# A change to a kernel

A Trainium2 kernel in raw Bass. Each change is traced through the code before it is run; then its result is given, and at the end why.

## The inputs

From the reference program:

~~~python
kernel_name = 'mk_perceiver_d2_seqx_r4_8350c2'
~~~

The reference program's inputs, by name, type and shape:

~~~text
x: float32 [32, 32, 256]
ctx_1024: float32 [32, 257, 256]
itok_BxS_8_8191: int32 [32, 32]
itok_BxS2_1_8191: int32 [32, 257]
mask_BxSxS2_if1: int32 [32, 32, 257]
L0_xattn_W_q: float32 [256, 256]
L0_xattn_W_k: float32 [256, 256]
L0_xattn_W_v: float32 [256, 256]
L0_xattn_W_o: float32 [256, 256]
L0_attn_w_qkv: float32 [256, 768]
L0_attn_b_qkv: float32 [768]
L0_attn_w_out: float32 [256, 256]
L0_attn_b_out: float32 [256]
L0_ffn_w_gate: float32 [768, 256]
L0_ffn_w_up: float32 [768, 256]
L0_ffn_w_down: float32 [256, 768]
L1_xattn_edge_index: int32 [2, 16]
L1_xattn_Wq: float32 [256, 256]
L1_xattn_bq: float32 [256]
L1_xattn_Wk: float32 [256, 256]
L1_xattn_bk: float32 [256]
L1_xattn_Wv: float32 [256, 256]
L1_xattn_bv: float32 [256]
L1_attn_lt_w_in: float32 [768, 256]
L1_attn_lt_b_in: float32 [768]
L1_attn_lt_w_out: float32 [256, 256]
L1_attn_lt_b_out: float32 [256]
L1_attn_st_w_in: float32 [768, 256]
L1_attn_st_b_in: float32 [768]
L1_attn_st_w_out: float32 [256, 256]
L1_attn_st_b_out: float32 [256]
L1_attn_protos: float32 [8, 256]
L1_attn_fus_w: float32 [256, 512]
L1_attn_fus_b: float32 [256]
L1_ffn_router_weight: float32 [256, 8]
L1_ffn_w1: float32 [8, 256, 704]
L1_ffn_w2: float32 [8, 352, 256]
~~~

## The kernel

This version passes the check below. Parts that the changes do not touch are left out, as marked.

~~~python
from contextlib import ExitStack
import math
import numpy as np
import concourse.bass as bass
from concourse import mybir
F32 = mybir.dt.float32
I32 = mybir.dt.int32
I16 = mybir.dt.int16
BF16 = mybir.dt.bfloat16
ALU = mybir.AluOpType
ACT = mybir.ActivationFunctionType
AX = mybir.AxisListType
NB, SQ, D, SK = 32, 32, 256, 257
NH, DH = 16, 16
P = 128
NT = NB * SQ // P
BT = P // SQ
KT = D // P
NG = NH // 4
FF = 768
FT = FF // P
QB = 32
NE, FE = 8, 352
FCH = [(0, 128), (128, 128), (256, 96)]
T_ALL = NT * P
MB = (2 * T_ALL - NE) // P + NE
XR = D + NE
# ... lines 28 to 35 stand in the diff
E_END = 514
NBLK = 3 * KT * FF // QB
IN_LATE = ("square", "inverse", "num", "prob", "pT", "kbd")
RATIO_OWN = 8100
IN_WN = ("pT", "prob", "o_own", "o", "oT0", "oT1", "yT")
SPLIT = NT - 2
def at_least(eng, sem, value):
    if isinstance(value, int) and value <= 0:
        return
    eng.wait_ge(sem, value)
def alone(eng, sem):
    eng.sem_inc(sem, 1)
class Steps:
    def __init__(self, sem):
        self.sem, self.base, self.n = sem, 0, 0
    def enter(self, i, first, per):
        self.start, self.per, self.first = self.base + self.n, per, first
# ... lines 53 to 56 left out
    def done(self, ins):
# ... lines 58 to 62 left out
    def link(self, eng, ins):
        eng.wait_ge(self.sem, self.done(ins))
class Uses:
    def __init__(self, order):
        self.index, self.first = {}, {}
        for n, (kind, t, b) in enumerate(order):
# ... lines 69 to 74 left out
    def __init__(self, tensor, at=0):
        self.tensor, self.at = tensor, at
# ... lines 77 to 89 left out
def build(nc, a, out):
    with ExitStack() as ctx:
        def sb(name, shape, dt=F32, where=ctx):
            return where.enter_context(nc.sbuf_tensor(name, shape, dt))
        def sem(name):
            return ctx.enter_context(nc.semaphore(name))
        psum = ctx.enter_context(nc.psum_tensor("psum", [P, 8, 512], F32))
        bank = [psum[:, i, :] for i in range(8)]
        cst = sb("cst", [P, C_END])
# ... lines 99 to 120 left out
        def attentions(block):
            ratio.append(distance_attention(nc, block, a, sb, first_own, given_back, gone, first_sem, second_sem, psum, bank, c, cst, x, w, loaded, x_loaded, wn, Region(late),
# ... lines 123 to 129 left out
        def ffn_and_context(block):
            cx.append(ContextTiles(lambda name, shape: sb(name, shape, F32, till_context), sem))
            segment.append(SegmentAttention(nc, Region(wn[:].rearrange("p n q -> p (n q)")), Region(shared),
                                            lambda name: stage_sem("sg_" + name), psum, bank, c, x, w, loaded))
            quantised_ffn(nc, block, given_back, a, lambda name, shape, dt=F32: sb(name, shape, dt, till_context), second_sem, bank, c, x, w, loaded,
# ... lines 135 to 139 left out
        def segments_and_experts(block):
            experts(nc, block, a, sb, Region(shared, segment[0].kept_end), stage_sem, bank, c, x, w, loaded, segment[0], tiles[0], given_back,
                    out)
        ratio, cx, segment, tiles, first_own, second_own = [], [], [], [], [], []
# ... lines 144 to 149 left out
class Consts:
    def __init__(self, cst):
        self.ident = cst[:, C_ID:C_ID + P]
        self.headq = cst[:, C_HEADQ:C_HEADQ + P]
        self.head = cst[:, C_HEAD:C_HEAD + 4]
        self.row = cst[:, C_ROW:C_ROW + 4]
        self.eq = cst[:, C_EQ:C_EQ + SQ]
        self.causal = cst[:, C_CAUSAL:C_CAUSAL + SQ]
        self.slope = cst[:, C_SLOPE:C_SLOPE + NG]
# ... lines 159 to 168 stand in the diff
        self.turned = [sb(f"near_turned{i}", [P, BT, KT, SK]) for i in range(2)]
        self.rows = [sb(f"near_rows{i}", [P, BT, 2, D]) for i in range(2)]
# ... lines 171 to 175 left out
        self.cst = sb("ex_cst", [P, E_END])
        self.cst_loaded, self.w1_loaded, self.w2_loaded, self.zeros_set = ready
        cst = self.cst
# ... lines 179 to 198 left out
def distance_attention(nc, block, a, sb_, own_sems, given_back, gone, sem, ratio_sem, psum, bank, c, cst, x, w, loaded, x_loaded, wn, late, early):
    with ExitStack() as own:
        def sb(name, shape, dt=F32):
            return sb_(name, shape, dt, own)
        PER = NBLK // (BT * (NT - 2))
        N = NT * BT
# ... lines 205 to 209 left out
        ctxT = [sb(f"ctxT{b}", [P, KT, SK]) for b in range(BT)]
        msk = [sb(f"msk{b}", [P, SK], I32) for b in range(BT)]
        kpos = [sb(f"kpos{b}", [P, SK], I32) for b in range(BT)]
        dist = [sb(f"dist{i}", [P, SK]) for i in range(2)]
        shut = sb("shut", [P, SK])
        bias = [sb(f"bias{i}", [P, NG, SK]) for i in range(2)]
        kT = [sb(f"kT{i}", [P, KT, SK]) for i in range(2)]
# ... lines 217 to 234 stand in the diff
        w_loaded = {name: sem("xa_loaded_" + name) for name in GROUPS["xattn"]}
# ... lines 236 to 247 stand in the diff
        last_ready, rden_ready, oT_ready = sem("last_ready"), sem("rden_ready"), sem("oT_ready")
        uses = {}
        for kind in [("xT", 0), ("q", 0), ("vl", 0)]:
            uses[kind] = len(uses) + 1
        for t in range(NT + 1):
            for kind in [("xT", t + 1), ("q", t + 1)]:
                if t + 1 < NT:
                    uses[kind] = len(uses) + 1
# ... lines 256 to 261 stand in the diff
        @block.sync
        def _(sp):
            sp.dma_start(x[:, 0, :], a["x"][:, 0, :]).then_inc(first_loaded, 16)
            sp.dma_start(cst[:], a["cst"]).then_inc(cst_loaded, 16)
# ... lines 266 to 272 stand in the diff
                    .then_inc(ctx_loaded[b], 16)
                sp.dma_start(msk[b][:], a["mask"][n].unsqueeze(0).broadcast_to([4, SQ, SK])) \
# ... lines 275 to 287 left out
        def _(act):
# ... lines 289 to 297 left out
            def xT_copy(t):
# ... lines 299 to 347 stand in the diff
        @block.tensor
        def _(pe):
            pe.wait_ge(cst_loaded, 16)
            def turn_x(t):
                pe.wait_ge(xn_ready, t + 1)
                pe.wait_ge(misc_done, uses["xT", t] - 1)
                for k in range(KT):
                    ins = nc.tensor.transpose(misc[:, P * k:P * k + P], xn[:, P * k:P * k + P], c.ident)
                ins.then_inc(misc_full, 1)
            def queries(t):
                pe.wait_ge(misc_done, uses["q", t] - 1)
                for m in range(KT):
                    for k in range(KT):
                        ins = nc.tensor.matmul(misc[:, P * m:P * m + P], w["xa_q"][:, k, P * m:P * m + P],
                                               xT[:, k, :], start=(m == 0 and k == 0),
# ... lines 363 to 416 stand in the diff
                pe.wait_ge(misc_done, uses["spread", t] - 1)
# ... lines 418 to 428 stand in the diff
                pe.wait_ge(misc_done, uses["out", t] - 1)
                for k in range(KT):
                    ins = nc.tensor.matmul(misc[:, 0:D], oT[:, k, :], w["xa_o"][:, k, :],
                                           start=(k == 0), stop=(k == KT - 1))
                ins.then_inc(misc_full, 1)
            def last_values():
                pe.wait_ge(last_loaded, 16)
                pe.wait_ge(misc_done, uses["vl", 0] - 1)
                for m in range(KT):
                    for k in range(KT):
                        ins = nc.tensor.matmul(misc[:, NB * m:NB * m + NB], w["xa_v"][:, k, P * m:P * m + P],
                                               last_T[:, k, :], start=(m == 0 and k == 0), stop=True,
                                               skip_group_check=True)
                ins.then_inc(misc_full, 1)
            turn_x(0)
            pe.wait_ge(w_loaded["xa_k"], 16)
# ... lines 445 to 448 left out
            queries(0)
            pe.wait_ge(w_loaded["xa_v"], 16)
# ... lines 451 to 488 stand in the diff
            pe.wait_ge(misc_done, uses["out", NT - 1])
# ... lines 490 to 493 left out
        def _(dve):
# ... lines 495 to 503 left out
            def distances(n):
                b = n % BT
                dve.wait_ge(ctx_loaded[b], 48 * (n // BT + 1))
                at_least(dve, bias_ready, 4 * (n - 2) + 4)
                st.done(nc.vector.tensor_scalar(dist[n % 2][:], kpos[b][:], qposf[:, n:n + 1], None, ALU.subtract))
                st.link(dve, nc.vector.tensor_scalar(shut[:], msk[b][:], 0.0, -BIG, ALU.is_equal, ALU.mult))
                nc.vector.scalar_tensor_tensor(dist[n % 2][:], shut[:], BIG, dist[n % 2][:], ALU.mult, ALU.add) \
                    .then_inc(dist_ready, 1)
            def rows_max(n):
                b = n % BT
                dve.wait_ge(bias_ready, 4 * n + 4)
# ... lines 515 to 541 stand in the diff
                    at_least(dve, misc_full, uses["spread", t - 2] if t > 1 else 0)
                nc.vector.tensor_tensor(
                    last_own[t % 2][:, :, b, :], prob[n % 2][:, :, SK - 1:SK].broadcast_to([P, NG, SQ]),
                    c.eq.unsqueeze(1).broadcast_to([P, NG, SQ]), ALU.mult).then_inc(last_ready, 1)
            def denominators(t):
                dve.wait_ge(p_ready, 4 * BT * (t + 1))
                at_least(dve, misc_full, uses["spread", t - 1] if t > 0 else 0)
                st.link(dve, nc.vector.tensor_scalar(rden[:], esum[t % 2][:], 1.0, None, ALU.add))
                st.link(dve, nc.vector.reciprocal(rden[:], rden[:]))
# ... lines 551 to 582 stand in the diff
                dve.sem_inc(oT_ready, 1)
            def add_output(t):
                dve.wait_ge(misc_full, uses["out", t])
                nc.vector.tensor_tensor(x[:, t, :], misc[:, 0:D], x[:, t, :], ALU.add).then_inc(misc_done, 1)
# ... lines 587 to 602 left out
            for n in range(N + 3):
                t, b = n // BT, n % BT
# ... lines 605 to 615 stand in the diff
                    distances(n + 1)
# ... lines 617 to 641 left out
        def _(pool):
# ... lines 643 to 645 left out
            def root(t):
                pool.wait_ge(var_ready, t + 1)
                nc.gpsimd.tensor_tensor(rstd[:], veps[:], c.half[:, 0:1], ALU.pow).then_inc(rstd_ready, 1)
            def biases(n):
                pool.wait_ge(dist_ready, n + 1)
# ... lines 651 to 691 left out
        ins = nc.tensor.transpose(dst[:, P * k:P * k + P], src[:, P * k:P * k + P], c.ident)
# ... lines 693 to 702 left out
        ins = nc.tensor.matmul(dst[:, 0:D], lhs_T[:, k, :], weight[:, k, :], start=(k == 0), stop=(k == n - 1))
    return ins
def spread_heads(eng, kbd, kT, head):
    src = kT[:].rearrange("p (b k) -> p b k", b=BT)
# ... lines 707 to 714 left out
def per_batch(nc, dst, left, right, col, first):
    for m in range(KT):
        for b in range(BT):
            for f in range(2):
                lo, at = 64 * f, col + P * m
# ... lines 720 to 728 left out
def weigh_values(nc, dst, pT, vbd, c):
    for i in range(NG):
        for pair in range(2):
            for two in range(2):
                rows, n = slice(64 * pair, 64 * pair + 64), 4 * i + 2 * two
                ins = nc.tensor.matmul(
# ... lines 735 to 737 left out
                    skip_group_check=True)
# ... lines 739 to 745 left out
        own, at = slice(SQ * h, SQ * h + SQ), DH * (h % 2)
        ins = nc.vector.tensor_tensor(
            o[own, :].rearrange("p (b i d) -> p i b d", b=BT, i=NG),
            shares(src)[own, :, :, at:at + DH],
            rden[own, :].rearrange("p (i b) -> p i b", b=BT).unsqueeze(3).broadcast_to([SQ, NG, BT, DH]), ALU.mult)
# ... lines 751 to 754 left out
def slots(eng, step, steps=None, per=None):
# ... lines 756 to 768 left out
class RatioAttention:
    def __init__(self, nc, sb, sem, psum, bank, c, x, w, loaded):
# ... lines 771 to 775 left out
        kT = sb("kT", [P, KT, P])
        kbd, k2bd = ([sb(f"{name}{i}", [P, KT, BT, 4, SQ]) for i in range(2)] for name in ("kbd", "k2bd"))
        v, vbd = sb("v", [P, D]), [sb(f"vbd{i}", [P, 2 * NG, 2, 33]) for i in range(2)]
        square, inverse, num, prob, pT = ([sb(f"{name}{i}", [P, NH, SQ]) for i in range(2)]
                                          for name in ("square", "inverse", "num", "prob", "pT"))
        mx, sums, rden = sb("mx", [P, NH]), sb("sums", [P, NG * BT]), sb("rden", [P, NG * BT])
# ... lines 782 to 784 left out
        st = Steps(sem("dve_steps"))
# ... lines 786 to 791 left out
        v_full, v_done, vbd_ready = sem("v_full"), sem("v_done"), sem("vbd_ready")
        s_full, s_read, inverse_ready = sem("s_full"), sem("s_read"), sem("inverse_ready")
        den_ready, ratio_ready, masked_ready = sem("den_ready"), sem("ratio_ready"), sem("masked_ready")
        sub_ready, p_ready, pT_ready = sem("sub_ready"), sem("p_ready"), sem("pT_ready")
# ... lines 796 to 800 left out
        def root(pool, n):
            pool.wait_ge(var_ready, n + 1)
            nc.gpsimd.tensor_tensor(rstd[n % 2][:], veps[n % 2][:], c.half[:, 0:1], ALU.pow).then_inc(rstd_ready, 1)
# ... lines 804 to 812 left out
        def pool_step(pool, u):
# ... lines 814 to 816 left out
            if there(u):
                pool.wait_ge(v_done, u + 1)
# ... lines 819 to 827 left out
            if there(u + 1):
# ... lines 829 to 831 left out
                for i, half in enumerate(HALVES):
                    pool.wait_ge(inverse_ready, 2 * n + i + 1)
                    nc.gpsimd.tensor_tensor(num[n % 2][:, half, :], square[n % 2][:, half, :],
                                            inverse[n % 2][:, half, :], ALU.mult).then_inc(ratio_ready, 1)
# ... lines 836 to 839 left out
        def act_own(act, n):
# ... lines 841 to 843 left out
            for h in range(4):
                mine, at = slice(SQ * h, SQ * h + SQ), DH * (h % 2)
# ... lines 846 to 854 left out
        def act_output(act, n):
            act.wait_ge(y_full, n + 1)
            nc.scalar.copy(x[:, n, :], y_bank[:, 0:D]).then_inc(y_done, 1)
        def act_exp(act, u):
            act.wait_ge(sub_ready, u + 1)
            at_least(act, pT_ready, u - 1)
            nc.scalar.activation(prob[u % 2][:], num[u % 2][:], ACT.Exp).then_inc(p_ready, 1)
# ... lines 862 to 907 left out
        def pe_start(pe):
            pe.wait_ge(loaded["ratio"], 16 * len(GROUPS["ratio"]))
            pe.wait_ge(consts_set, 1)
            for k in range(KT):
                ins = nc.tensor.matmul(qk_bank[:, 0:D], wide[:, k, :], w["ra_o"][:, k, :], start=(k == 0),
                                       stop=(k == KT - 1))
            ins.then_inc(row_full, 1)
# ... lines 915 to 1018 left out
        self.pool_start, self.pe_start, self.dve_start, self.dve_row = pool_start, pe_start, dve_start, dve_row
# ... lines 1020 to 1022 left out
        self.xT_done, self.qk_done, self.v_done, self.s_read, self.o_full = xT_done, qk_done, v_done, s_read, o_full
        self.y_done = y_done
def quantised_ffn(nc, block, given_back, a, sb_, sem, bank, c, x, w, loaded, wn, cx, ratio, shared, segment):
    def sb(name, shape, dt=F32):
        return sb_("ff_" + name, shape, dt)
# ... lines 1028 to 1037 left out
    RING = [bank[i] for i in (4, 5, 6, 0, 1)]
    sig = xn[:].rearrange("p (i t) d -> p i (t d)", i=2)
    X, G, U, H, O = range(5)
    peak, top, most = sb("peak", [P, 5, 2 * FT]), sb("top", [P, 5]), sb("most", [1, 5])
    scale, inv, share = sb("scale", [P, 5]), sb("inv", [P, 5]), sb("share", [P, 5])
# ... lines 1043 to 1048 left out
    st = Steps(fsem("dve_steps"))
# ... lines 1050 to 1062 left out
    shared.at = max(shared.at, segment.ahead)
# ... lines 1064 to 1071 left out
    def turned(copy, n):
        src = RING[n % len(RING)].rearrange("p (j o) -> p j o", j=4)
        if n < 6:
            dst = (w_gate_T, w_up_T)[n // 3]
            return copy(dst[:].rearrange("p k (o q) -> p (k o) q", q=P)[:, 4 * (n % 3):4 * (n % 3) + 4, :], src)
        i = n - 6
        return copy(w_down_T[:].rearrange("p f (o q) -> p (f o) q", q=P)[:, 4 * i:4 * i + 4, :], src)
# ... lines 1079 to 1097 left out
        for i, at in enumerate((slice(0, FIRST), slice(FIRST, NT))):
# ... lines 1099 to 1191 left out
        for done in (ratio.xT_done, ratio.qk_done, ratio.v_done, ratio.s_read):
# ... lines 1193 to 1412 left out
        ctxT, rows = cx.turned + far[0], cx.rows + far[1]
# ... lines 1414 to 1417 left out
        mx, nb = sb("mx", [P, 1]), [sb(f"nb{i}", [P, 1]) for i in range(2)]
        prob, esum = [sb(f"prob{i}", [P, SK]) for i in range(2)], [sb(f"esum{i}", [P, 1]) for i in range(2)]
        rden = [sb(f"rden{i}", [P, 1]) for i in range(2)]
        pT, mix, mixT = sb("pT", [P, 2, P]), sb("mix", [P, D]), sb("mixT", [P, KT, P])
        x_bank, k_bank, s_bank, p_bank, a_bank, m_bank, y_bank, c_bank = bank[0:8]
        st = Steps(sem("dve_steps"))
# ... lines 1424 to 1428 left out
        xT_full, xT_done, k_full, k_done = sem("xT_full"), sem("xT_done"), sem("k_full"), sem("k_done")
        s_full, nb_ready, e_ready = sem("s_full"), sem("nb_ready"), sem("e_ready")
# ... lines 1431 to 1491 left out
        def pe_start(pe):
            pe.wait_ge(loaded["cross"], 16 * len(GROUPS["cross"]))
            for j in range(KT):
                for k in range(KT):
                    ins = nc.tensor.matmul(c_bank[:, D * j:D * j + D], w["cx_q"][:, k, P * j:P * j + P],
                                           w["cx_k"][:, k, :], start=(j == 0 and k == 0), stop=True,
                                           skip_group_check=True)
            ins.then_inc(fold_full, 1)
            pe.wait_ge(consts_set, 1)
            first = True
            for i, (left, right) in enumerate(((w["cx_k"], w["cx_bq"]), (w["cx_q"], w["cx_bk"]))):
                for m in range(KT):
                    for k in range(KT):
                        nc.tensor.matmul(y_bank[:, KT * i + m:KT * i + m + 1], left[:, k, P * m:P * m + P],
                                         right[:, k:k + 1], start=first, stop=True, skip_group_check=True)
                        first = False
            for k in range(KT):
                ins = nc.tensor.matmul(y_bank[:, 2 * KT:2 * KT + 1], bias_wide[:, k, :], w["cx_bk"][:, k:k + 1],
                                       start=False, stop=True, skip_group_check=True)
            ins.then_inc(consts_full, 1)
# ... lines 1512 to 1616 left out
        self.pool_start, self.act_start, self.pe_start, self.dve_start = pool_start, act_start, pe_start, dve_start
# ... lines 1618 to 1625 left out
        def sb(name, shape):
            return (in_wn if name in IN_WN or name[0:-1] in IN_WN else in_shared).take(shape)
        column, xT = in_shared.take([P, KT]), in_shared.take([P, NT, KT, P])
        self.turned, self.kept_end = xT, in_shared.at
# ... lines 1630 to 1634 left out
        qT, kT = [sb(f"qT{i}", [P, KT, P]) for i in range(2)], sb("kT", [P, KT, P])
        kbd = [sb(f"kbd{i}", [P, KT, BT, 4, SQ]) for i in range(2)]
        v, vbd = sb("v", [P, D]), [sb(f"vbd{i}", [P, 2 * NG, 2, 33]) for i in range(2)]
        score, prob = [sb(f"score{i}", [P, NH, SQ]) for i in range(2)], [sb(f"prob{i}", [P, NH, SQ]) for i in range(2)]
        pT, mx = [sb(f"pT{i}", [P, NH, SQ]) for i in range(2)], sb("mx", [P, NH])
# ... lines 1640 to 1653 left out
        st = Steps(sem("dve_steps"))
# ... lines 1655 to 1662 left out
        vbd_ready, s_full, s_read, sub_ready = sem("vbd_ready"), sem("s_full"), sem("s_read"), sem("sub_ready")
        p_ready, pT_ready = sem("p_ready"), sem("pT_ready")
# ... lines 1665 to 1770 left out
        def pe_start(pe):
            pe.wait_ge(loaded["segs"], 16 * len(GROUPS["segs"]))
            for j in range(KT):
                for k in range(KT):
                    ins = nc.tensor.matmul(fold_bank[:, D * j:D * j + D], w["lt_o"][:, k, P * j:P * j + P],
                                           w["fus"][:, k, :], start=(j == 0 and k == 0), stop=True,
                                           skip_group_check=True)
            ins.then_inc(fold_full, 1)
            pe.wait_ge(fold_done, 1)
            pe.wait_ge(consts_set, 1)
            for k in range(KT):
                nc.tensor.matmul(row_bank[:, 0:D], wide[:, k, :], fold[:, k, :], start=(k == 0), stop=False,
                                 skip_group_check=True)
                nc.tensor.matmul(row_bank[:, 0:D], wide[:, KT + k, :], w["fus"][:, k, :], start=False, stop=True,
                                 skip_group_check=True)
            for m in range(KT):
                for k in range(KT):
                    ins = nc.tensor.matmul(row_bank[:, D + m:D + m + 1], w["st_o"][:, k, P * m:P * m + P],
                                           w["st_bv"][:, k, :], start=False, stop=True, skip_group_check=True)
            ins.then_inc(row_full, 1)
# ... lines 1791 to 1829 left out
        def scores(pe, n):
            pe.wait_ge(kbd_ready, n + 1)
            pe.wait_ge(q_ready, n + 1)
            at_least(pe, s_read, n)
            per_batch(nc, s_banks, tokens(qT[n % 2]), heads_apart(kbd[n % 2]), 0, True).then_inc(s_full, 1)
            at_least(pe, vb_done, v_use["v", n] - 1)
            project_tokens(nc, v_part, xT[:, n // 2], w[kinds[n % 2] + "_qkv"][:, :, 2 * D:3 * D]) \
                .then_inc(vb_full, 1)
        def values(pe, n):
            pe.wait_ge(pT_ready, n + 1)
            pe.wait_ge(vbd_ready, n + 1)
            at_least(pe, o_read, n)
            weigh_values(nc, o_banks, pT[n % 2], vbd[n % 2], c).then_inc(o_full, 1)
# ... lines 1843 to 1976 left out
        self.pool_start, self.act_start, self.pe_start, self.dve_start = pool_start, act_start, pe_start, dve_start
        self.pool, self.act, self.pe, self.dve = pool_step, act_step, pe_step, dve_step
        self.fold_done, self.row_ready, self.s_full = fold_done, row_ready, s_full
        self.features, self.off_maximum, self.dve_turn, self.short, self.add = features, off_maximum, turn, short, add
        self.values, self.last_y, self.fused_near, self.fused_far = values, last_y, fused_near, fused_far
        self.act_own, self.act_exp, self.act_y, self.act_v, self.scores = act_own, act_exp, act_y, act_v, scores
# ... lines 1983 to 2017 left out
def experts(nc, block, a, sb_, region, sem, bank, c, x, w, loaded, segment, ex, given_back, out):
    if True:
        def sb(name, shape, dt=F32):
            return region.take(shape, dt)
# ... lines 2022 to 2027 left out
        RING = 4
# ... lines 2029 to 2031 left out
        logit, raw, prob = sb("logit", [P, NT, NE]), sb("raw", [P, NT, NE]), sb("prob", [P, NT, NE])
        rest, tie, hot = sb("rest", [P, NT, NE]), sb("tie", [P, NT, NE]), sb("hot", [P, 2, NT, NE])
        both, most, which = sb("both", [P, NT, NE], BF16), sb("most", [P, NT]), sb("which", [P, NT])
# ... lines 2035 to 2048 left out
        last, after = sb("last", [P, NE]), sb("after", [P, MB, NE])
        expert, expert_i = sb("expert", [P, MB]), sb("expert_i", [P, MB], I32)
        is_expert = sb("is_expert", [P, MB, NE])
        rows = [sb(f"rows{i}", [P, XR]) for i in range(RING)]
# ... lines 2053 to 2055 left out
        mine, weight, warm = sb("mine", [P, NE]), sb("weight", [P, RING]), kept("warm", [P, 1])
# ... lines 2057 to 2059 left out
        st = Steps(esem("dve_steps"))
# ... lines 2061 to 2148 left out
        def _(act):
# ... lines 2150 to 2168 left out
            def turned(j):
                act.wait_ge(rT_full, j + 1)
                at_least(act, up_full, j - 1)
                nc.scalar.copy(rT[j % 2][:], rT_bank[j % 2][:, 0:D]
                               .rearrange("p (k t) -> p k t", k=KT)).then_inc(rT_done, 1)
            def weigh_block(j):
# ... lines 2175 to 2177 left out
                nc.scalar.activation(o[j % RING][:], o_bank[j % 2][:, 0:D], ACT.Copy,
                                     scale=weight[:, j % RING:j % RING + 1]).then_inc(o_ready, 1)
# ... lines 2180 to 2196 left out
            def turn_x(n, first, count):
                pe.wait_ge(xn_ready, first + count)
                if n > 2:
                    pe.wait_ge(xT_done, n - 2)
                for j in range(count):
                    ins = turn_tokens(nc, bank[turned_in[first]][:, D * j:D * j + D], xn[:, first + j, :], c)
                ins.then_inc(xT_full, 1)
# ... lines 2204 to 2303 left out
        def _(dve):
# ... lines 2305 to 2409 left out
            nc.vector.tensor_scalar(expert_i[:], expert[:], float(NE - 1), None, ALU.min).then_inc(expert_ready, 1)
# ... lines 2411 to 2421 left out
            def turned(j):
                dve.wait_ge(gT_full, j + 1)
                at_least(dve, o_full, j - 1)
                nc.vector.tensor_copy(gT[j % 2][:, 0:2, :], gT_bank[j % 2][:, 0:2 * P]
                                      .rearrange("p (i t) -> p i t", i=2))
                nc.vector.tensor_copy(gT[j % 2][0:FE - 2 * P, 2, :], gT_bank[j % 2][0:FE - 2 * P, 2 * P:3 * P]) \
                    .then_inc(gT_done, 1)
# ... lines 2429 to 2451 left out
def _constants():
    cst = np.zeros((P, C_END), np.float32)
    p = np.arange(P)[:, None]
    cst[:, C_ID:C_ID + P] = np.eye(P)
# ... lines 2456 to 2467 stand in the diff
    cst[:, C_ONES:C_ONES + SQ] = 1.0
    cst[:, C_SEL:C_SEL + 64] = p // SQ == np.arange(64)[None] // DH
    cst[:, C_PAIR:C_PAIR + 2] = p // SQ % 2 == np.arange(2)[None]
    return cst
def _expert_constants():
    cst = np.zeros((P, E_END), np.float32)
# ... lines 2474 to 2490 left out
def kernel(**inputs):
# ... lines 2492 to 2538 left out
    views["odd_blocks"] = nc.dram_tensor("odd_blocks", (T_ALL + P, D), F32).ap()
    views["rows"] = nc.dram_tensor("expert_rows", (T_ALL, XR), F32).ap()
# ... lines 2541 to 2543 left out
~~~

## The check

Each version is built for the chip and then run in the instruction-level simulator with its race detector on. The run must end, and the outputs must be finite and agree with the reference within bounds. A version can fail by a data race, a semaphore race, a deadlock, NaN or inf, wrong values, a read of memory that it has not written, or a refusal by the build. The simulator fills memory that was never written with NaN and refuses most reads of bytes that still belong to an earlier tile. The race detector takes semaphore waits and drains, with what follows from them, as order. Queue order serves between TensorE's matmuls and transposes, except in the row-tile case below; on another engine it does not order a compute instruction's write after an earlier compute instruction's read, whatever the distance. It also counts as data races, when nothing orders them, two engines on one PSUM bank and 32-partition quadrant, reads included; two matmuls from different row tiles of one tiling mode into one bank and quadrant; and two Pool instructions in which different Q7 cores both read or both write the same 16 partitions, the cores being counted from each operand's start partition. A wait on an engine's compute instruction covers its earlier compute instructions. Most reads of SBUF or PSUM bytes last written under another tensor's name are refused, padding included.

## Change 1, to the kernel above

~~~diff
--- before.py
+++ after.py
@@ -28,8 +28,8 @@
 ROUND = 1.5 * 2.0 ** 23
 BIG = 3e38
 LN_EPS = 1e-5
-C_ID, C_HEADQ, C_HEAD, C_ROW, C_EQ, C_CAUSAL, C_SLOPE, C_EXP8, C_LAST, C_HALF, C_ONES, C_QUARTER, C_HEAD8, C_PAIR, C_SEL = (
-    0, 128, 256, 260, 264, 296, 328, 332, 340, 356, 372, 404, 408, 416, 418)
+C_ID, C_HEADQ, C_HEAD, C_ROW, C_EQ, C_CAUSAL, C_SLOPE, C_EXP8, C_LAST, C_HALF, C_ONES, C_QUARTER, C_TWO, C_LESS, C_PAIR, C_SEL = (
+    0, 128, 256, 260, 264, 296, 328, 332, 340, 356, 372, 404, 408, 410, 416, 418)
 C_END = 482
 E_BELOW, E_ONES, E_IOTA, E_TRI, E_K128, E_J128, E_J, E_TOK, E_TILE, E_DUMMY = (
     0, 128, 256, 384, 448, 456, 480, 504, 505, 513)
@@ -159,10 +159,11 @@
         self.exp8 = cst[:, C_EXP8:C_EXP8 + 8]
         self.last = cst[0:16, C_LAST:C_LAST + 16]
         self.half = cst[:, C_HALF:C_HALF + 16]
-        self.head8 = cst[:, C_HEAD8:C_HEAD8 + 8]
+        self.two = cst[:, C_TWO:C_TWO + 2]
+        self.less = cst[:, C_LESS:C_LESS + 2]
         self.quarter = cst[:, C_QUARTER:C_QUARTER + 4]
         self.ones = cst[:, C_ONES:C_ONES + SQ]
-        self.sel = cst[:, C_SEL:C_SEL + 64]
+        self.sel = cst[:, C_SEL:C_SEL + 64].rearrange("p (m d) -> p m d", m=2)
         self.pair = cst[:, C_PAIR:C_PAIR + 2]
 class ContextTiles:
     def __init__(self, sb, sem):
@@ -217,18 +218,18 @@
         v = [sb(f"v{b}", [P, 2, D]) for b in range(BT)]
         s_sb = [sb(f"s_sb{i}", [P, NG, SK]) for i in range(2)]
         prob = [sb(f"prob{i}", [P, NG, SK]) for i in range(2)]
-        mx, negm = sb("mx", [P, BT, NG]), sb("negm", [P, BT, NG])
+        negm = sb("negm", [P, BT, NG])
         esum, rden = [sb(f"esum{i}", [P, BT, NG]) for i in range(2)], sb("rden", [P, BT, NG])
         pT = [sb(f"pT{i}", [P, NG, 2, P]) for i in range(2)]
         last_own = [sb(f"last_own{i}", [P, NG, BT, SQ]) for i in range(2)]
         rden_own = sb("rden_own", [P, NG, BT, SQ])
         o_last, o_all = (sb(name, [P, KT, BT, SQ]) for name in ("o_last", "o_all"))
-        o_keys = sb("o_keys", [P, BT, KT, SQ])
+        o_keys = sb("o_keys", [P, KT, BT, SQ])
         oT, xn, xT = sb("oT", [P, KT, P]), sb("xn", [P, D]), sb("xT", [P, KT, P])
         stat, mv, rstd = sb("stat", [P, 6]), sb("mv", [P, 2]), sb("rstd", [P, 1])
         veps = sb("veps", [P, 1])
-        qbd = [sb(f"qbd{i}", [P, KT, BT, 4, SQ]) for i in range(2)]
-        sc, pt, kv, oo, misc = bank[0:2], bank[2:4], bank[4:6], bank[6], bank[7]
+        qbd = [sb(f"qbd{i}", [P, KT, BT, 2, SQ]) for i in range(2)]
+        sc, ring, oo, misc = [bank[i] for i in (0, 1, 4, 5)], bank[2:4], bank[6], bank[7]
         ctx_loaded = [sem(f"ctx_loaded{b}") for b in range(BT)]
         cst_loaded, wn_loaded, pos_loaded = sem("cst_loaded"), sem("wn_loaded"), sem("pos_loaded")
         first_loaded, last_loaded = sem("first_loaded"), sem("last_loaded")
@@ -236,12 +237,10 @@
         st = Steps(sem("xa_dve_steps"))
         scales_ready, pool_steps = sem("scales_ready"), Steps(sem("xa_pool_steps"))
         pos_ready, round_set = sem("pos_ready"), sem("round_set")
-        k_full, k_done = [sem("k0_full"), sem("k1_full")], [sem("k0_done"), sem("k1_done")]
-        v_full, v_done = sem("v_full"), sem("v_done")
+        ring_full, ring_done = ([sem(f"ring{i}_{what}") for i in range(2)] for what in ("full", "done"))
         misc_full, misc_done = sem("misc_full"), sem("misc_done")
         s_full, s_done, qbd_ready = sem("s_full"), sem("s_done"), sem("qbd_ready")
-        negm_ready, p_ready = sem("negm_ready"), sem("p_ready")
-        pt_full, pt_done = sem("pt_full"), [sem("pt0_done"), sem("pt1_done")]
+        p_ready = sem("p_ready")
         pv_done, keys_read = sem("pv_done"), sem("keys_read")
         var_ready, rstd_ready, xn_ready = sem("var_ready"), sem("rstd_ready"), sem("xn_ready")
         dist_ready, bias_ready = sem("dist_ready"), sem("bias_ready")
@@ -256,6 +255,29 @@
             for kind in [("spread", t - 1), ("out", t - 1)]:
                 if t > 0:
                     uses[kind] = len(uses) + 1
+        passes = {}
+        for n in range(N + 1):
+            for kind in ("k0", "k1", "v"):
+                if n < N:
+                    passes[kind, n] = len(passes)
+            for kind in ("p0", "p1"):
+                if n > 0:
+                    passes[kind, n - 1] = len(passes)
+        def ring_of(kind, n):
+            return ring[passes[kind, n] % 2]
+        def ring_free(pe, kind, n):
+            use = passes[kind, n]
+            at_least(pe, ring_done[use % 2], use // 2)
+        def ring_filled(kind, n, ins):
+            ins.then_inc(ring_full[passes[kind, n] % 2], 1)
+        def ring_holds(eng, kind, n):
+            use = passes[kind, n]
+            eng.wait_ge(ring_full[use % 2], use // 2 + 1)
+        def ring_read(kind, n, ins):
+            ins.then_inc(ring_done[passes[kind, n] % 2], 1)
+        def ring_copied(eng, kind, n):
+            use = passes[kind, n]
+            eng.wait_ge(ring_done[use % 2], use // 2 + 1)
         ratio = RatioAttention(nc, lambda name, shape: (late if name[0:-1] in IN_LATE else early).take(shape),
                                lambda name: ratio_sem("ra_" + name), psum, bank, c, x, w, loaded)
         FINAL = N - BT
@@ -266,7 +288,7 @@
             def context(n):
                 b = n % BT
                 if n >= BT:
-                    sp.wait_ge(v_full, n - BT + 1)
+                    ring_holds(sp, "v", n - BT)
                     sp.wait_ge(dist_ready, n - BT + 1)
                 sp.dma_start(ctxT[b][:], a["ctx_T"][n]).then_inc(ctx_loaded[b], 16)
                 sp.dma_start(kpos[b][:], a["kpos"][n].unsqueeze(0).broadcast_to([P, SK])) \
@@ -299,49 +321,57 @@
                 act.wait_ge(misc_full, uses["xT", t])
                 nc.scalar.copy(xT[:], misc[:, 0:D].rearrange("p (k n) -> p k n", k=KT)).then_inc(misc_done, 1)
             def keys(n, m):
-                act.wait_ge(k_full[m], n + 1)
+                kind = ("k0", "k1")[m]
+                ring_holds(act, kind, n)
                 at_least(act, s_full, 4 * (n - 2) + 4)
-                nc.scalar.copy(kT[n % 2][:, m, :], kv[m][:, 0:SK]).then_inc(k_done[m], 1)
+                ring_read(kind, n, nc.scalar.copy(kT[n % 2][:, m, :], ring_of(kind, n)[:, 0:SK]))
+            def values(n):
+                ring_holds(act, "v", n)
+                at_least(act, pv_done, n - BT + 1)
+                ring_read("v", n, nc.scalar.copy(v[n % BT][:], ring_of("v", n)[:].rearrange("p (k n) -> p k n", k=2)))
             def exps(n, g):
                 if not 0 <= n < N:
                     return
                 t, b = n // BT, n % BT
                 if g == 0:
-                    act.wait_ge(negm_ready, n + 1)
-                    at_least(act, pt_full, 2 * (n - 2) + 2)
+                    if n >= 2:
+                        ring_holds(act, "p1", n - 2)
                     at_least(act, last_ready, n - 1)
                     at_least(act, rden_ready, t - 1)
-                nc.scalar.activation(prob[n % 2][:, g, :], s_sb[n % 2][:, g, :], ACT.Exp,
+                act.wait_ge(s_done, 4 * n + g + 1)
+                nc.scalar.activation(prob[n % 2][:, g, :], s_sb[n % 2][:, g, :], ACT.Exp, scale=-1.0,
                                      bias=negm[:, b, g:g + 1], accum_out=esum[t % 2][:, b, g:g + 1]) \
                     .then_inc(p_ready, 1)
+            def turned(n, j):
+                kind = ("p0", "p1")[j]
+                ring_holds(act, kind, n)
+                at_least(act, pv_done, n - 1)
+                ring_read(kind, n, nc.scalar.copy(pT[n % 2][:, 2 * j:2 * j + 2, :, :], ring_of(kind, n)[:]
+                                                  .rearrange("p (g i n) -> p g i n", g=2, i=2)))
             xT_copy(0)
             for n in range(N + 2):
                 t, b = n // BT, n % BT
                 exps(n - 1, 0)
+                if b == 1 and t + 1 < NT:
+                    xT_copy(t + 1)
                 if n < N:
                     keys(n, 0)
-                if n >= 2:
-                    act.wait_ge(pt_full, 2 * (n - 2) + 2)
-                    at_least(act, pv_done, n - 3)
-                    nc.scalar.copy(pT[n % 2][:, 2:4, :, :], pt[1][:].rearrange("p (g i n) -> p g i n", g=2, i=2)) \
-                        .then_inc(pt_done[1], 1)
                 exps(n - 1, 1)
                 if n < N:
                     keys(n, 1)
                 exps(n - 1, 2)
+                exps(n - 1, 3)
                 if n < N:
-                    act.wait_ge(v_full, n + 1)
-                    at_least(act, pv_done, n - BT + 1)
-                    nc.scalar.copy(v[b][:], kv[0][:].rearrange("p (k n) -> p k n", k=2)).then_inc(v_done, 1)
+                    values(n)
                 if n == 0:
                     act.wait_ge(misc_full, uses["vl", 0])
                     nc.scalar.copy(v_last[:], misc[:, 0:KT * NB].rearrange("p (k n) -> p k n", k=KT)) \
                         .then_inc(misc_done, 1)
-                exps(n - 1, 3)
-                if b == 1 and t + 1 < NT:
-                    xT_copy(t + 1)
                 if n >= N:
                     ratio.act(act, n - N - 3)
+                if 0 <= n - 1 < N:
+                    turned(n - 1, 0)
+                    turned(n - 1, 1)
             act.sem_inc(gone, 1)
             for u in range(-1, SPLIT + 1):
                 ratio.act(act, u)
@@ -363,54 +393,58 @@
                                                stop=(m == KT - 1 and k == KT - 1), skip_group_check=True)
                 ins.then_inc(misc_full, 1)
             def keys(n, m):
-                at_least(pe, (v_done, k_done[1])[m], n)
+                kind = ("k0", "k1")[m]
+                ring_free(pe, kind, n)
                 for k in range(KT):
-                    ins = nc.tensor.matmul(kv[m][:, 0:SK], w["xa_k"][:, k, P * m:P * m + P], ctxT[n % BT][:, k, :],
-                                           start=(k == 0), stop=(k == KT - 1))
-                ins.then_inc(k_full[m], 1)
+                    ins = nc.tensor.matmul(ring_of(kind, n)[:, 0:SK], w["xa_k"][:, k, P * m:P * m + P],
+                                           ctxT[n % BT][:, k, :], start=(k == 0), stop=(k == KT - 1))
+                ring_filled(kind, n, ins)
             def values(n):
-                pe.wait_ge(k_done[0], n + 1)
+                ring_free(pe, "v", n)
                 for i in range(2):
                     for k in range(KT):
-                        ins = nc.tensor.matmul(kv[0][:, D * i:D * i + D], ctxT[n % BT][:, k, P * i:P * i + P],
+                        ins = nc.tensor.matmul(ring_of("v", n)[:, D * i:D * i + D],
+                                               ctxT[n % BT][:, k, P * i:P * i + P],
                                                w["xa_v"][:, k, :], start=(i == 0 and k == 0),
                                                stop=(i == 1 and k == KT - 1), skip_group_check=True)
-                ins.then_inc(v_full, 1)
-            def scores(n, gs):
+                ring_filled("v", n, ins)
+            def scores(n):
                 t, b = n // BT, n % BT
-                if gs[0] == 0:
-                    pe.wait_ge(k_done[0], n + 1)
-                    pe.wait_ge(k_done[1], n + 1)
-                    pe.wait_ge(qbd_ready, t + 1)
-                for g in gs:
-                    lo = 64 * (g % 2)
-                    at_least(pe, s_done, 4 * n + g - 1)
-                    nc.tensor.matmul(sc[g % 2][:, 0:SK],
-                                     qbd[t % 2][lo:lo + 64, g // 2, b, :, :].rearrange("p h q -> p (h q)"),
-                                     kT[n % 2][lo:lo + 64, g // 2, :], start=True, stop=True).then_inc(s_full, 1)
-            def turn_p(n):
-                for j in range(2):
-                    pe.wait_ge(p_ready, 4 * n + 2 * j + 2)
-                    at_least(pe, pt_done[j], n)
-                    for g in (2 * j, 2 * j + 1):
-                        for i in range(2):
-                            at = 2 * P * (g % 2) + P * i
-                            ins = nc.tensor.transpose(pt[j][:, at:at + P], prob[n % 2][:, g, P * i:P * i + P],
-                                                      c.ident)
-                    ins.then_inc(pt_full, 1)
+                ring_copied(pe, "k0", n)
+                ring_copied(pe, "k1", n)
+                pe.wait_ge(qbd_ready, t + 1)
+                at_least(pe, s_done, 4 * n)
+                for r in range(NG):
+                    rows = slice(SQ * r, SQ * r + SQ)
+                    for m in range(KT):
+                        ins = nc.tensor.matmul(sc[r][64 * m:64 * m + 64, 0:SK],
+                                               qbd[t % 2][rows, m, b, :, :].rearrange("p h q -> p (h q)"),
+                                               kT[n % 2][rows, m, :], start=True, stop=True)
+                    ins.then_inc(s_full, 1)
+            def turn_p(n, j):
+                kind = ("p0", "p1")[j]
+                pe.wait_ge(p_ready, 4 * n + 2 * j + 2)
+                ring_free(pe, kind, n)
+                for r in (2 * j, 2 * j + 1):
+                    for i in range(2):
+                        at = 2 * P * (r % 2) + P * i
+                        ins = nc.tensor.transpose(ring_of(kind, n)[:, at:at + P], prob[n % 2][:, r, P * i:P * i + P],
+                                                  c.ident)
+                ring_filled(kind, n, ins)
             def weighted(n):
-                pe.wait_ge(pt_done[0], n + 1)
-                pe.wait_ge(pt_done[1], n + 1)
-                pe.wait_ge(v_done, n + 1)
-                if n % 2 == 0:
-                    at_least(pe, keys_read, n // 2)
-                for gp in range(KT):
+                b = n % BT
+                for kind in ("v", "p0", "p1"):
+                    ring_copied(pe, kind, n)
+                if b == 0:
+                    at_least(pe, keys_read, n // BT)
+                for m in range(KT):
                     for i in range(2):
-                        for half in range(2):
-                            g, at = 2 * gp + half, D * (n % 2) + P * gp
-                            ins = nc.tensor.matmul(oo[64 * half:64 * half + 64, at:at + P],
-                                                   v[n % BT][:, i, 64 * g:64 * g + 64], pT[n % 2][:, g, i, :],
-                                                   start=(n % 2 == 0 and gp == 0 and i == 0), stop=True,
+                        for r in range(NG):
+                            at = 64 * (KT * b + m)
+                            ins = nc.tensor.matmul(oo[SQ * r:SQ * r + SQ, at:at + 64],
+                                                   v[b][:, i, P * m + SQ * r:P * m + SQ * r + SQ],
+                                                   pT[n % 2][:, r, i, 64 * m:64 * m + 64],
+                                                   start=(b == 0 and m == 0 and i == 0), stop=True,
                                                    skip_group_check=True)
                 ins.then_inc(pv_done, 1)
             def spread(t):
@@ -418,11 +452,12 @@
                 pe.wait_ge(last_ready, BT * (t + 1))
                 pe.wait_ge(rden_ready, t + 1)
                 for i, src in enumerate((last_own[t % 2], rden_own)):
-                    for half in range(2):
-                        ins = nc.tensor.matmul(
-                            misc[64 * half:64 * half + 64, D * i:D * i + D], c.sel,
-                            src[:].rearrange("p (j two) b q -> p two j (b q)", two=2)[:, half, :, :],
-                            start=(i == 0), stop=True, skip_group_check=True)
+                    for m in range(KT):
+                        for r in range(NG):
+                            at = D * i + P * m
+                            ins = nc.tensor.matmul(misc[SQ * r:SQ * r + SQ, at:at + P], c.sel[:, m, :],
+                                                   src[:, r, :, :].rearrange("p b q -> p (b q)"),
+                                                   start=(i == 0 and m == 0), stop=True, skip_group_check=True)
                 ins.then_inc(misc_full, 1)
             def output(t):
                 pe.wait_ge(oT_ready, t + 1)
@@ -451,38 +486,37 @@
             values(0)
             last_values()
             pe.wait_ge(w_loaded["xa_o"], 16)
-            for n in range(N + 4):
+            for n in range(N + 3):
                 t, b = n // BT, n % BT
+                if b == 1 and t + 1 < NT:
+                    turn_x(t + 1)
+                if b == 2 and t + 1 < NT:
+                    queries(t + 1)
                 if 0 < n < N:
                     pe.wait_ge(ctx_loaded[b], 48 * (t + 1))
                     keys(n, 0)
                     keys(n, 1)
                     values(n)
-                if b == 1 and t + 1 < NT:
-                    turn_x(t + 1)
-                if b == 2 and t + 1 < NT:
-                    queries(t + 1)
                 if b == 3 and 0 < t < NT:
                     output(t - 1)
+                if n == N:
+                    weighted(n - 2)
+                    pe.wait_ge(s_done, 4 * N)
+                    ratio.pe_start(pe)
+                    ratio.pe(pe, -3)
+                if 0 <= n - 1 < N:
+                    turn_p(n - 1, 0)
                 if n < N:
-                    scores(n, (0, 1))
-                if 0 <= n - 2 < N:
+                    scores(n)
+                if 0 <= n - 2 < N and n != N:
                     weighted(n - 2)
                 if b == 2 and t > 0:
                     spread(t - 1)
-                if n < N:
-                    scores(n, (2, 3))
                 if 0 <= n - 1 < N:
-                    turn_p(n - 1)
-                if n == N - 1:
-                    pe.wait_ge(k_done[1], N)
-                    ratio.pe_start(pe)
-                    pe.wait_ge(v_done, N)
-                    ratio.pe(pe, -3)
+                    turn_p(n - 1, 1)
                 if n == N:
                     ratio.pe(pe, -2)
-            pe.wait_ge(s_done, 4 * N)
-            pe.wait_ge(keys_read, 2 * NT)
+            pe.wait_ge(keys_read, NT)
             ratio.pe(pe, -1)
             output(NT - 1)
             ratio.pe(pe, 0)
@@ -515,27 +549,21 @@
                 at_least(dve, p_ready, 4 * (n - 2) + 4)
                 for g in range(NG):
                     dve.wait_ge(s_full, 4 * n + g + 1)
-                    nc.vector.tensor_tensor_reduce(s_sb[n % 2][:, g, :], sc[g % 2][:, 0:SK], bias[n % 2][:, g, :],
-                                                   1.0, float("-inf"), ALU.add, ALU.max, mx[:, b, g:g + 1]) \
+                    nc.vector.tensor_tensor_reduce(s_sb[n % 2][:, g, :], sc[g][:, 0:SK], bias[n % 2][:, g, :],
+                                                   1.0, float("inf"), ALU.add, ALU.min, negm[:, b, g:g + 1]) \
                         .then_inc(s_done, 1)
-                dve.wait_ge(s_done, 4 * n + 4)
-                nc.vector.tensor_scalar(negm[:, b, :], mx[:, b, :], -1.0, None, ALU.mult).then_inc(negm_ready, 1)
             def spread_queries(t):
                 dve.wait_ge(misc_full, uses["q", t])
                 at_least(dve, s_full, 4 * BT * (t - 1))
                 for m in range(KT):
                     src = misc[:, P * m:P * m + P].rearrange("p (b q) -> p b q", b=BT)
                     ins = nc.vector.tensor_tensor(
-                        qbd[t % 2][:, m, :, :, :], src.unsqueeze(2).broadcast_to([P, BT, 4, SQ]),
-                        c.quarter.unsqueeze(1).unsqueeze(3).broadcast_to([P, BT, 4, SQ]), ALU.mult)
+                        qbd[t % 2][:, m, :, :, :], src.unsqueeze(2).broadcast_to([P, BT, 2, SQ]),
+                        c.less.unsqueeze(1).unsqueeze(3).broadcast_to([P, BT, 2, SQ]), ALU.mult)
                 ins.then_inc(misc_done, 1)
                 dve.wait_ge(misc_done, uses["q", t])
                 dve.sem_inc(qbd_ready, 1)
-            def copy_turned(n):
-                dve.wait_ge(pt_full, 2 * n + 1)
-                at_least(dve, pv_done, n - 1)
-                nc.vector.tensor_copy(pT[n % 2][:, 0:2, :, :], pt[0][:].rearrange("p (g i n) -> p g i n", g=2, i=2)) \
-                    .then_inc(pt_done[0], 1)
+            def last_probs(n):
                 t, b = n // BT, n % BT
                 dve.wait_ge(p_ready, 4 * n + 4)
                 if b == 0:
@@ -551,32 +579,23 @@
                 nc.vector.tensor_tensor(
                     rden_own[:], rden[:].rearrange("p b g -> p g b").unsqueeze(3).broadcast_to([P, NG, BT, SQ]),
                     c.eq.unsqueeze(1).unsqueeze(1).broadcast_to([P, NG, BT, SQ]), ALU.mult).then_inc(rden_ready, 1)
-            def own_heads_of(i):
-                t, b = i // 2, 2 * (i % 2)
-                dve.wait_ge(pv_done, 2 * i + 2)
+            def own_heads_of(t):
+                dve.wait_ge(pv_done, BT * (t + 1))
                 at_least(dve, oT_ready, t)
-                mine = o_keys[:, b:b + 2, :, :].rearrange("p b j q -> p (b j) q")
-                for h in range(4):
-                    src = oo[:].rearrange("p (n h q) -> p n h q", n=2 * KT, h=4)[:, :, h, :]
-                    if h == 0:
-                        st.link(dve, nc.vector.tensor_scalar(mine, src, c.head[:, 0:1], None, ALU.mult))
-                    elif h < 3:
-                        st.link(dve, nc.vector.scalar_tensor_tensor(mine, src, c.head[:, h:h + 1], mine, ALU.mult,
-                                                                    ALU.add))
-                    else:
-                        nc.vector.scalar_tensor_tensor(mine, src, c.head[:, h:h + 1], mine, ALU.mult, ALU.add) \
-                            .then_inc(keys_read, 1)
+                src = oo[:].rearrange("p (b m h q) -> p h m b q", b=BT, m=KT, h=2)
+                st.link(dve, nc.vector.tensor_scalar(o_keys[:], src[:, 0], c.two[:, 0:1], None, ALU.mult))
+                nc.vector.scalar_tensor_tensor(o_keys[:], src[:, 1], c.two[:, 1:2], o_keys[:], ALU.mult, ALU.add) \
+                    .then_inc(keys_read, 1)
             def combine(t):
                 each = [P, KT, BT, SQ]
                 dve.wait_ge(misc_full, uses["spread", t])
-                dve.wait_ge(keys_read, 2 * t + 2)
+                dve.wait_ge(keys_read, t + 1)
                 at_least(dve, misc_full, uses["out", t - 1] if t > 0 else 0)
                 spread = misc[:].rearrange("p (i j b q) -> p i j b q", i=2, j=KT, b=BT)
                 st.link(dve, nc.vector.tensor_tensor(
                     o_last[:], spread[:, 0], v_last[:, :, BT * t:BT * t + BT].unsqueeze(3).broadcast_to(each),
                     ALU.mult))
-                st.link(dve, nc.vector.tensor_tensor(o_all[:], o_last[:],
-                                                     o_keys[:].rearrange("p b j q -> p j b q"), ALU.add))
+                st.link(dve, nc.vector.tensor_tensor(o_all[:], o_last[:], o_keys[:], ALU.add))
                 nc.vector.tensor_tensor(oT[:].rearrange("p k (b q) -> p k b q", b=BT), spread[:, 1], o_all[:],
                                         ALU.mult).then_inc(misc_done, 1)
                 dve.wait_ge(misc_done, uses["spread", t])
@@ -605,11 +624,11 @@
                 if n in (FINAL, FINAL + 1):
                     ratio.norm_stats(dve, n - FINAL)
                 if 0 <= n - 2 < N:
-                    copy_turned(n - 2)
+                    last_probs(n - 2)
                 if b == 0 and t + 1 < NT:
                     norm_stats(t + 1)
-                if b in (0, 2) and n >= BT:
-                    own_heads_of(n // 2 - 2)
+                if b == 2 and t > 0:
+                    own_heads_of(t - 1)
                 if b == 1 and t > 0:
                     denominators(t - 1)
                 if n + 1 < N:
@@ -2456,12 +2475,14 @@
     cst[:, C_HEADQ:C_HEADQ + P] = (p % 64) // DH == np.arange(P)[None] // SQ
     cst[:, C_HEAD:C_HEAD + 4] = (p % 64) // DH == np.arange(4)[None]
     cst[:, C_QUARTER:C_QUARTER + 4] = cst[:, C_HEAD:C_HEAD + 4] * DH ** -0.5
-    cst[:, C_HEAD8:C_HEAD8 + 8] = p // DH == np.arange(8)[None]
+    cst[:, C_TWO:C_TWO + 2] = p // DH % 2 == np.arange(2)[None]
+    cst[:, C_LESS:C_LESS + 2] = cst[:, C_TWO:C_TWO + 2] * -DH ** -0.5
     cst[:, C_ROW:C_ROW + 4] = p // SQ == np.arange(4)[None]
     cst[:, C_EQ:C_EQ + SQ] = p % SQ == np.arange(SQ)[None]
     cst[:, C_CAUSAL:C_CAUSAL + SQ] = np.where(np.arange(SQ)[None] > p % SQ, -1e9, 0.0)
     ratio = 2.0 ** (-8.0 / NH)
-    cst[:, C_SLOPE:C_SLOPE + NG] = [[ratio ** (4 * g + q // SQ + 1) for g in range(NG)] for q in range(P)]
+    cst[:, C_SLOPE:C_SLOPE + NG] = [[-ratio ** (8 * (q // 64) + 2 * r + q // SQ % 2 + 1) for r in range(NG)]
+                                    for q in range(P)]
     cst[:, C_EXP8:C_EXP8 + 8] = np.arange(8)[None] - 8.0
     cst[0:16, C_LAST:C_LAST + 16] = np.eye(16)
     cst[:, C_HALF:C_HALF + 16] = -0.5
~~~

### Trace

1. Hunks in order.
 - Constants: `head8` goes, and `two` at 408:410 and `less` at 410:412 take its columns. `sel` becomes `[P, 2, 32]`.
 - Buffers: `mx` goes. `o_keys` becomes `[P, KT, BT, SQ]` and `qbd` halves. `sc` is banks 0,1,4,5, `ring` is banks 2,3, `oo` is 6, `misc` is 7.
 - Semaphores: the k, v and pt ones are replaced by `ring_full[2]` and `ring_done[2]`, with the table `passes`, and the negm one goes.
 - SP waits on the ring for `v`.
 - ACT gets `keys`, `values`, `turned`, an `exps` with scale -1, and an earlier `xT_copy`.
 - PE gets 32-row scores in four banks, split `turn_p`, new `weighted` and `spread`, a reordered loop and a moved ratio start.
 - DVE gets a min-reduce, two-head queries, and `own_heads_of` once per tile.
 - `_constants` sets TWO, LESS and a negated slope.

2. Head layout. Chunk m, rows 32r to 32r+31 hold heads 8m+2r+h, h = p//16%2. `less` masks by that h. The score output is `sc[r][64 * m:64 * m + 64]`, so its partition is 64m+32h+q. The slope exponent `8 * (q // 64) + 2 * r + q // SQ % 2 + 1` gives the same head plus one. `qposf` and the mask repeat per 32 partitions, as this layout still needs.

3. Sign. `-DH ** -0.5` parses as -(DH^-0.5), and `-ratio ** (...)` likewise. The tile holds -s, its min is -max(s), and ACT forms exp(-(-s) + (-max s)). A masked `dist` is -3e38*3e38 = -inf, which a negative slope turns into +inf: in the chip's arithmetic the min ignores it and exp gives 0. The body of `biases` past its first wait is left out; a product by the slope negates cleanly.

4. Values. `pT[.., r, i, 64m+32h+q]` meets `v[b][:, i, P*m+32r : +32]`, landing at partition 32r+f, column 64(2b+m)+32h+q. The view "p (b m h q) -> p h m b q" decodes 128b+64m+32h+q. `c.two` keeps h = f//16. The largest column is 64*7+64 = 512, one bank.

5. Do the accumulation bits survive? In `weighted`, each quadrant r gets `start` at b=0, m=0, i=0, which clears that bank × quadrant. Then m=1, i=0 and all later b start on clear columns and overwrite, and i=1 adds. In `spread`, `start=(i == 0 and m == 0)` hits each r once and the later columns are disjoint. In `scores`, m=0 covers quadrants 0,1 and m=1 covers 2,3, so two starts do not meet.

6. `spread`: sel column 32m+d selects p//32 = 2m+d//16, which is (m, h). Output row 32r+d is feature 128m+32r+d, matching `v_last` and `spread[:, 0]`.

7. Row tiles. K=32 puts r in four row tiles. Could two share a bank and quadrant? Each r has its own bank `sc[r]`, and both m matmuls share one row tile. `s_full` counts across row tiles; the Trainium skill's TensorE page says matmuls start and complete in program order, so the g-th increment belongs to r = g. The starts used here, 32r for the score inputs and 64m for their outputs, are among the 0/32/64/96 that page gives for tile positions.

8. Ring order. n=0: k0=0, k1=1, v=2. n=1: 3,4,5, then p0(0)=6, p1(0)=7. n=2: 8,9,10,11,12. PE emits k0,k1,v(n), p0(n-1), p1(n-1). ACT reads keys 0, keys 1, values, turned 0, turned 1, the same order. v(0) needs `ring_done[0]` ≥ 1, from k0(0). k0(1)=3 needs `ring_done[1]` ≥ 1, from k1(0). p1(0)=7 needs `ring_done[1]` ≥ 3, from v(1)=5. Each semaphore has one incrementing engine, so no wait is met by a foreign increment. Each bank alternates a PE write with an ACT read.

9. Reuse in SBUF.
 - `kT`: `s_full` ≥ 4(n-2)+4.
 - `v`: `pv_done` ≥ n-3 covers weighted(n-4).
 - `pT`: `pv_done` ≥ n-1 covers weighted(n-2).
 - `prob`: p1(n-2) full plus `last_ready` ≥ n-1.
 - `s_sb` and `negm`: `p_ready` ≥ 4(n-2)+4; readers wait for `s_done` ≥ 4n+g+1, which covers the removed `negm_ready`.
 - `ctxT`: v(n-4) full, after both key passes.
 - `o_keys`: `oT_ready` ≥ t before rewriting.

10. Is there a cycle in a middle trip, n=6 (t=1, b=2)? PE: queries(2), keys, values, turn_p(5,0), scores(6) after `s_done` ≥ 24, then weighted(4) waiting `keys_read` ≥ 1. DVE trip 6 calls `own_heads_of(0)`, needing `pv_done` ≥ 4, met by weighted(3) at PE trip 5. spread(0) needs last_probs(3) and denominators(0), both at DVE trip 5. turn_p(5,0) needs exps(5,0..1), which need `s_done` from DVE trip 5 and keys(6,0), already issued. It closes.

11. Moved `turn_x(t+1)` now precedes keys(4t+1), and ACT's `xT_copy` sits after exps(4t,0). Could the DVE producer of `xn_ready` wait on exps(4t, g ≥ 1)? At trip 4t+1 the printed DVE waits reach only p_ready for 4t-1: last_probs(4t-1), denominators(t-1), rows_max(4t+1). Producing `xn` after the rows_max(4t+1) call would already have blocked the earlier order, where turn_x preceded those scores. The trip's exact call lines are left out. The misc order xT(t+1), q(t+1), spread(t-1), out(t-1) still matches `uses`.

12. Tail, N=32. At PE n=32, weighted(30) needs turned(30,1), done at ACT trip 31; `s_done` ≥ 128 frees banks 0,1,4,5 before `ratio.pe_start` and `ratio.pe(-3)`. ACT's ratio.act(-3) precedes turned(31,·), and PE's ratio.pe(-3) precedes turn_p(31,0), so the orders agree. weighted(31) is at n=33 and spread(7) at n=34, inside range(35). `own_heads_of(7)` at DVE trip 34 waits `pv_done` ≥ 32. `keys_read` reaches 8 = NT. Ratio's bank assignments are left out; the old order already let steps -3 and -2 run with only banks 4,5 released.

13. Operands. `src[:, 1]` from PSUM is three free dims with the single other tensor in SBUF, and `c.two` is a [P,1] scalar: one PSUM tensor input, legal. K=128, M=32 outputs start at 32r. SBUF use shrinks. Hidden users of `c.head8` or the flat `c.sel` cannot be seen.

14. Weighing: no failure follows from the printed lines. The riskiest new access is the four-row-tile score write, closed by one bank per r and `at_least(pe, s_done, 4 * n)`. Next is the shared ring, closed by identical PE and ACT orders. Residual risk lies in the left-out loop lines and the bias body. The forecast is a pass.

Verdict before the run: it passes the check (chance of passing: 77 in 100).

### Result

The version was refused by the build.

~~~text
AssertionError: scalar_tensor_tensor: in0 lowers to [[4096, 128], [64, 2], [128, 4], [1, 32]], which has 3 free dimensions of more than one element; the compiler back end takes at most two besides the partition dimension (contiguous dimensions merge: slice or rearrange the operand so that they do, or issue one scalar_tensor_tensor per outer index) (the compiler back end: "ScalarTensorTensor instruction requires 2D or 3D inputs")
  line 122, in attentions: ratio.append(distance_attention(nc, block, a, sb, first_own, given_back, gone, first_sem, second_sem, psum, bank, c, cst, x, w, loaded, x_loaded, wn, Region(late),
  line 527, in distance_attention: @block.vector
  line 631, in _: own_heads_of(t - 1)
  line 587, in own_heads_of: nc.vector.scalar_tensor_tensor(o_keys[:], src[:, 1], c.two[:, 1:2], o_keys[:], ALU.mult, ALU.add) \
~~~

## Trying a fix

The message refuses `in0` of the `scalar_tensor_tensor` in `own_heads_of`. `src` decodes a bank column as 128b+64m+32h+q and orders the axes h, m, b, q. Fixing h at 1 leaves [64, 2] for m, [128, 4] for b and [1, 32] for q; 4096 by 128 is the partition dimension. With m outside b neither pair merges, since 4 steps of 128 do not make 64, and q spans 32 of every 64 columns. Three free dimensions exceed this instruction's two. The change set this off by reading m and b in one call with m outside b; the old view had n and q only. Each call must keep two. Slicing only the `scalar_tensor_tensor` by m leaves b and q, and keeps the new `o_keys` layout, `combine` and the single `st.link`; the preceding `tensor_scalar` was accepted.

~~~diff
--- before.py
+++ after.py
@@ -585,6 +585,8 @@
                 src = oo[:].rearrange("p (b m h q) -> p h m b q", b=BT, m=KT, h=2)
                 st.link(dve, nc.vector.tensor_scalar(o_keys[:], src[:, 0], c.two[:, 0:1], None, ALU.mult))
-                nc.vector.scalar_tensor_tensor(o_keys[:], src[:, 1], c.two[:, 1:2], o_keys[:], ALU.mult, ALU.add) \
-                    .then_inc(keys_read, 1)
+                for m in range(KT):
+                    ins = nc.vector.scalar_tensor_tensor(o_keys[:, m, :, :], src[:, 1, m, :, :], c.two[:, 1:2],
+                                                         o_keys[:, m, :, :], ALU.mult, ALU.add)
+                ins.then_inc(keys_read, 1)
             def combine(t):
                 each = [P, KT, BT, SQ]
~~~

Each call now reads [128, 4] and [1, 32], and its `o_keys` slice is contiguous. The halves are disjoint, both follow the linked `tensor_scalar`, and `keys_read` on the last call covers the earlier one, so its count stays one per tile. No space is added. The refusal stopped the build early, so the four-row-tile scores, the ring and the left-out loop lines remain unrun; a fault hidden there is the main risk. Chance of passing: 77 in 100.

The patched version failed with a data race.

~~~text
RaceCondition: Single-core race (core 0)
WRITE(shut) without proper synchronization with prior op READ(shut) which is DVE instruction #15, but this WRITE is only synchronized with DVE instructions through #14.
Prior Instruction I-4239 : DVE TensorScalarPtr wait:S[xa_dve_steps]>=8 out=[dt.float32@dist1_set:[[257, 128], [1, 257]]] in=[dt.float32@shut_set:[[257, 128], [1, 257]], 300000000000000000000000000000000000000, dt.float32@dist1_set:[[257, 128], [1, 257]]] op0=AluOpType.mult reverse0=False op1=AluOpType.add reverse1=False apply_transpose=False is_tensor_scalar_addr=False is_scalar_tensor_tensor=True is_tensor_tensor_scan=False negate_second_output=False  update:S[dist_ready]++1
[cut]
~~~

### A second try, on top of the first

The refusal is gone, so the first cause and patch held; a race that the build stop hid now shows. The prior read is the `scalar_tensor_tensor` of an odd `distances`, likely `distances(1)`: output `dist1`, inputs `shut`, 3e38 and `dist1`, and only `dist_ready` incremented. The unsynchronised write is likely `shut` in the next `distances`, whose `st.done` and `bias_ready` ≥ 4(n-2)+4 do not cover `distances(n - 1)`; DVE order does not cover a write after a read. The change removed `dve.wait_ge(s_done, 4 * n + 4)` from `rows_max` together with the negation. That wait on DVE's own reduces also covered every earlier DVE instruction. A repair needs a wait or an explicit drain between read and write. A wait for `dist_ready` would serve `shut` alone; restoring this one covers whatever else leaned on it. The message is cut after its first instruction.

~~~diff
--- before.py
+++ after.py
@@ -553,4 +553,5 @@
                                                    1.0, float("inf"), ALU.add, ALU.min, negm[:, b, g:g + 1]) \
                         .then_inc(s_done, 1)
+                dve.wait_ge(s_done, 4 * n + 4)
             def spread_queries(t):
                 dve.wait_ge(misc_full, uses["q", t])
~~~

Each `rows_max(n)` again ends after its four reduces, so the following `distances` is ordered after the earlier read of `shut`, provided the left-out call order is the one likely there. The wait asks only for increments DVE has already issued, so it adds no cycle and no count changes. The removed negation and `negm_ready` stay out. The main risks are orders that the removed `own_heads_of` links gave, and the ring and ratio tail. Chance of passing: 77 in 100.

The patched version passed the check.

The pass confirms both edits together, unrun on a chip; the per-m split got past the build in the first run. The patch cures both faults and keeps the min-reduce without the negation. The wait orders all later DVE instructions after the four reduces, more than `shut` alone needs. Which two calls of `distances` raced, and that a `rows_max` lies between them, rest on left-out call lines and a message that is cut. "would serve `shut` alone" is false: waiting for `dist_ready` also covers DVE instructions before the one that raises it.

## Why change 1 failed

Neighbouring dims merge only when the outer step equals the inner step times its count; the build's message limits `scalar_tensor_tensor` to two after merging. Before the change, `"p (b j) q"` for `mine` and `n=2 * KT` for the source kept two. The check's rule for `shut` is that DVE queue order does not order a write after an earlier read; the removed `s_done` wait, which stood in `rows_max` after the four reduces and before the negation, had supplied the order.

On a chip. The build refuses this version, so no program exists and nothing reaches a chip.

The trace in hindsight. Step 13 went wrong. It described `src[:, 1]` as "three free dims with the single other tensor in SBUF" and called it legal on the ground of the single PSUM input. It counted the dims correctly but never asked how many this instruction accepts, nor whether they merge. Step 4 had already decoded the same view, and used it only to confirm values.

The diff also held a strong hint. The removed code flattened both operands of each `scalar_tensor_tensor`, and the order swap to `"p b j q -> p j b q"` was left to a `tensor_tensor` in `combine`. The change moved that swap into the stricter instruction. The exact limit comes from the message.

Step 9 was also incomplete: it replaced the removed `negm_ready` for ACT, but not the removed `dve.wait_ge(s_done, 4 * n + 4)`, a wait of DVE on its own instructions. Its list of reused SBUF buffers leaves out `shut`, which every `distances(n)` rewrites. The build had stopped before any run, so this race showed only once the operand was mended; the patched version, with the wait back in `rows_max`, passed.

To carry over. When a change gives an operand of `scalar_tensor_tensor` that has no broadcast dims a new view, shape or layout, write out its [step, count] pairs, merge those where the outer step equals inner step times count, and check that at most two free dims remain; legality for one vector instruction does not carry over to another. When a change removes a wait of an engine other than TensorE on its own instructions, list every buffer that the engine accesses both before and after it, with at least one of the two a write, and find for each pair what other wait or explicit drain still orders it.
